# A change to a kernel

A Trainium2 kernel in raw Bass. Each change is traced through the code before it is run; then its result is given, and at the end why.

## The inputs

From the reference program:

~~~python
kernel_name = 'mk_flamingo_gated_d2_seqx_r8_cc2f31'
~~~

The reference program's inputs, by name, type and shape:

~~~text
x: float32 [4, 256, 256]
ctx_512: float32 [4, 256, 64]
g_xattn: float32 [2]
g_ffn: float32 [2]
L0_xattn_Wq: float32 [64, 64]
L0_xattn_Wk: float32 [64, 64]
L0_xattn_gamma_raw: float32 []
L0_ffn_gate_weight: float32 [8, 256]
L0_ffn_gate_up_weights: float32 [8, 352, 256]
L0_ffn_down_weights: float32 [8, 256, 176]
L0_ffn_shared_gate_up: float32 [704, 256]
L0_ffn_shared_down: float32 [256, 352]
L1_xattn_Wq: float32 [2048, 256]
L1_xattn_w_kc_q: float32 [16, 128, 192]
L1_xattn_w_kc_kv: float32 [16, 128, 64]
L1_xattn_W_qr: float32 [16, 192, 64]
L1_xattn_W_kr: float32 [16, 64, 64]
L1_xattn_Wo: float32 [256, 2048]
L1_ffn_gate_w: float32 [256, 16]
L1_ffn_expert_bias: float32 [16]
L1_ffn_shared_gate_w: float32 [256, 128]
L1_ffn_shared_up_w: float32 [256, 128]
L1_ffn_shared_down_w: float32 [128, 256]
L1_ffn_experts_gate_up: float32 [16, 256, 256]
L1_ffn_experts_down: float32 [16, 128, 256]
~~~

## The kernel

This version passes the check below. Parts that the changes do not touch are left out, as marked.

~~~python
from contextlib import ExitStack
import numpy as np
import concourse.bass as bass
from concourse import mybir
F32 = mybir.dt.float32
F32R = mybir.dt.float32r
U32 = mybir.dt.uint32
I32 = mybir.dt.int32
BF16 = mybir.dt.bfloat16
ALU = mybir.AluOpType
ACT = mybir.ActivationFunctionType
AX_X = mybir.AxisListType.X
P = 128
B, S, D = 4, 256, 256
T = B * S
NT = T // P
KD = D // P
NCH = T // 512
C = 64
# ... lines 20 to 25 left out
E1, F1 = 16, 128
NBLK = 2 * T // P + E1 - 1
NGB, NYB = 4, 4
# ... lines 29 to 39 stand in the diff
WC = 2 * 2 * P + D
PW = 2 * D + 2 * CQ + 2 * C + 2 * D
# ... lines 42 to 46 left out
def build(nc, a, out):
    with ExitStack() as ctx:
        def sb(name, shape, dt=F32):
            return ctx.enter_context(nc.sbuf_tensor(name, shape, dt))
        def sem(name):
            return ctx.enter_context(nc.semaphore(name))
        def sems(prefix, *names):
# ... lines 54 to 60 stand in the diff
        iota = sb("iota", [P, E1])
        sel0 = sb("sel0", [E0, P])
        zero = sb("zero", [P, 512], F32R)
        gates = sb("gates", [P, 5])
        tg = sb("tg", [P, 5])
        cc = sb("cc", [P, 4])
        bn = sb("bn", [P, NT, 6])
        mv = sb("mv", [P, NT, 2])
        rstd = sb("rstd", [P, NT])
        var = sb("var", [P, NT])
        root = sb("root", [P, NT])
# ... lines 72 to 77 left out
        rg_h = sb("rg_h", [P, 2, KD, E1], F32R)
        rg_l = sb("rg_l", [P, 2, KD, E1], F32R)
        bias1 = sb("bias1", [P, E1])
        sc = sb("sc", [P, NT, E1])
# ... lines 82 to 88 left out
        idx8 = sb("idx8", [P, NT, 8], U32)
# ... lines 90 to 96 stand in the diff
        raw = [sb(f"ffn_raw{i}", [P, WC]) for i in range(2)]
        wt_h = [sb(f"ffn_w_h{i}", [P, WC], F32R) for i in range(2)]
        wt_l = [sb(f"ffn_w_l{i}", [P, WC], F32R) for i in range(2)]
        silu = [sb(f"silu{i}", [P, 512]) for i in range(2)]
        hid = [sb(f"hid{i}", [P, 512]) for i in range(2)]
        hid_h = [sb(f"hid_h{i}", [P, 512], F32R) for i in range(2)]
        hid_l = [sb(f"hid_l{i}", [P, 512], F32R) for i in range(2)]
        GU = 2 * 2 * P
        with ExitStack() as st:
            def lsb(name, shape, dt=F32):
                return st.enter_context(nc.sbuf_tensor(name, shape, dt))
# ... lines 108 to 122 left out
        with ExitStack() as st:
            def lsb(name, shape, dt=F32):
                return st.enter_context(nc.sbuf_tensor(name, shape, dt))
            cosq = lsb("cosq", [P, JT, S])
            sinq = lsb("sinq", [P, JT, S])
            w_h = [lsb(f"att_w_h{i}", [P, GOFF], F32R) for i in range(2)]
# ... lines 129 to 135 stand in the diff
            rden = lsb("rden", [P, 2, 2])
# ... lines 137 to 140 left out
        with ExitStack() as st:
            def lsb(name, shape, dt=F32):
                return st.enter_context(nc.sbuf_tensor(name, shape, dt))
            cells = lsb("moe_w", [P, E1 * CELL])
            cst = lsb("route_const", [P, NCST])
            ohs = lsb("one_hots", [P, NT, 2, E1])
            chosen = lsb("chosen", [P, NT, E1], BF16)
            wts = lsb("pick_weight", [P, NT, 2])
# ... lines 149 to 170 stand in the diff
            taken = lsb("route_taken", [1, NBLK, E1])
            owner = lsb("route_owner", [1, NBLK])
            first_of = lsb("route_first", [1, NBLK])
# ... lines 174 to 187 stand in the diff
            def __init__(self, eng, name):
                self.eng, self.sem, self.n = eng, sem(name), 0
            def did(self, ins):
                self.n += 1
                ins.then_inc(self.sem, 1)
            def wait(self):
                self.eng.wait_ge(self.sem, self.n)
            def link(self, ins):
                self.did(ins)
                self.wait()
# ... lines 198 to 203 left out
        s_gact, s_rgh, s_rgl, s_zz = sem("gates_activated"), sem("router_h_ready"), sem("router_l_ready"), sem("zero_ready")
# ... lines 205 to 214 left out
        s_wh, s_wl, s_fc = sems("att", "w_h_ready", "w_l_ready", "f_ready")
        s_q, s_cs, s_rp, s_qh, s_ql = sems(
            "q", "done", "cos_sin_ready", "rope_done", "stack_h_ready",
            "stack_l_ready")
        s_sc, s_nm, s_ex, s_rd, s_tr, s_ev = sems(
            "softmax", "scores_done", "max_ready", "exp_ready", "inverse_sum_ready",
            "probs_transposed", "probsT_ready")
# ... lines 222 to 231 stand in the diff
            "moe", "x_transposed", "xT_ready", "gateup_done", "silu_ready", "hidden_ready", "hidden_transposed",
# ... lines 233 to 244 stand in the diff
                for t in range(first, first + 4) if g is None else (first + 2 * g, first + 2 * g + 1):
                    seq.did(nc.vector.bn_stats(bn[:, t, :], x[:, t, :]))
                if g == 0:
                    return
                seq.wait()
# ... lines 250 to 254 left out
            def act_root(self, act):
                assert not self.by_bits
                act.wait_ge(self.var, self.i + 1)
                nc.scalar.activation(root[:, self.tiles], var[:, self.tiles], ACT.Sqrt).then_inc(self.root, 1)
            def scale(self, dve, seq):
                self.invert(dve, seq)
                self.refine(seq)
                self.apply(seq)
# ... lines 263 to 279 left out
            def refine(self, seq):
                r, w, v = rstd[:, self.tiles], root[:, self.tiles], var[:, self.tiles]
                seq.link(nc.vector.tensor_tensor(w, r, r, ALU.mult))
                seq.link(nc.vector.tensor_tensor(w, w, v, ALU.mult))
                seq.link(nc.vector.tensor_scalar(w, w, -0.5, 1.5, ALU.mult, ALU.add))
                seq.did(nc.vector.tensor_tensor(r, r, w, ALU.mult))
            def apply(self, seq):
                seq.wait()
                for t in range(4 * self.hf, 4 * self.hf + 4):
                    ins = nc.vector.tensor_scalar(xn[:, t, :], x[:, t, :], mv[:, t, 0:1], rstd[:, t:t + 1],
# ... lines 290 to 295 stand in the diff
                return bank[self.banks[g]][:].rearrange("p (k n) -> p k n", k=KD), xT_h[:, :, cols], xT_l[:, :, cols]
            def pe_transpose(self, pe):
                for g in range(2):
                    pe.wait_ge(self.ln, 2 * self.i + g + 1)
# ... lines 300 to 306 left out
            def act_high(self, act):
                for g in range(2):
                    b, h, _ = self.views(g)
                    act.wait_ge(self.tr, 2 * self.i + g + 1)
                    nc.scalar.activation(h, b, ACT.Copy).then_inc(self.h, 1)
            def low(self, dve):
                for g in range(2):
                    b, h, lo = self.views(g)
                    dve.wait_ge(self.h, 2 * self.i + g + 1)
                    nc.vector.tensor_tensor(lo, b, h, ALU.subtract).then_inc(self.l, 1)
# ... lines 317 to 319 left out
        first_norm, later_norm = sems("l0_att_norm", *norm_steps[0:3]) + [None] * 3, sems("norm", *norm_steps)
# ... lines 321 to 335 stand in the diff
                self.norm.pe_whole(pe)
                pe.wait_ge(s_rgl, 1)
                ne, cols = self.ne, slice(self.hf * 512, (self.hf + 1) * 512)
                parts = [(xh, rh, k) for xh, rh in ((xT_h, rg_h), (xT_h, rg_l), (xT_l, rg_h)) for k in range(KD)]
                for m, (xh, rh, k) in enumerate(parts):
                    last = nc.tensor.matmul(bank[self.tbank][0:ne, :], rh[:, self.layer, k, 0:ne], xh[:, k, cols],
                                            start=(m == 0), stop=(m == len(parts) - 1))
                last.then_inc(self.lT, 1)
            def act_logits(self, act):
                act.wait_ge(self.lT, self.hf + 1)
                nc.scalar.activation(lgT[0:self.ne, :], bank[self.tbank][0:self.ne, :],
                                     ACT.Copy).then_inc(self.lTc, 1)
            def pe_turn_logits(self, pe):
                pe.wait_ge(self.lTc, self.hf + 1)
                ne = self.ne
                for t in range(4):
                    last = nc.tensor.matmul(bank[self.lbank][:, t * ne:(t + 1) * ne], lgT[0:ne, t * P:(t + 1) * P],
                                            ident[0:ne, 0:ne], start=True, stop=True, is_transpose=True)
                last.then_inc(self.logit, 1)
# ... lines 355 to 395 left out
        def rows_pe(r, pe):
            pe.wait_ge(r.cTc, r.hf + 1)
            nc.tensor.matmul(bank[6][:], sel0[:], combT[:, r.hf * 512:(r.hf + 1) * 512],
                             start=True, stop=True).then_inc(r.row, 1)
        def comb_act(r, act):
            act.wait_ge(r.cT, r.hf + 1)
            nc.scalar.activation(combT[:, r.hf * 512:(r.hf + 1) * 512], bank[r.cbank][0:E0, :],
                                 ACT.Copy).then_inc(r.cTc, 1)
# ... lines 404 to 415 stand in the diff
            for t in range(t0, t0 + 4):
                seq.did(nc.vector.max(top8[:, t, :], sel[:, t, :]))
            seq.wait()
            for t in range(t0, t0 + 4):
                seq.did(nc.vector.max_index(idx8[:, t, :], top8[:, t, :], sel[:, t, :]))
            seq.wait()
            seq.link(nc.vector.tensor_copy(idxf[:, ts, :], idx8[:, ts, 0:2]))
            io = iota[:].unsqueeze(1).broadcast_to([P, 4, E1])
            for j in range(2):
                seq.did(nc.vector.tensor_tensor(ohs[:, ts, j, :], io, idxf[:, ts, j:j + 1].broadcast_to([P, 4, E1]),
                                                ALU.is_equal))
            seq.wait()
# ... lines 428 to 434 stand in the diff
            nc.tensor.matmul(ps[:, 0:4, :], tri[:, 0:P], chosen[:, t0:t0 + 4, :], start=True, stop=False,
                             skip_group_check=True)
            for t in range(t0):
                nc.tensor.matmul(ps[:, 0:5, :], tri[:, P:2 * P], chosen[:, t:t + 1, :].broadcast_to([P, 5, E1]),
                                 start=False, stop=False, skip_group_check=True)
            for t in range(3 + hf):
                last = nc.tensor.matmul(ps[:, t + 1:4 + hf, :], tri[:, P:2 * P],
# ... lines 442 to 454 stand in the diff
            dve.wait_ge(s_cst, 16)
# ... lines 456 to 475 left out
        def owners(seq):
# ... lines 477 to 488 left out
            seq.link(nc.vector.scalar_tensor_tensor(out=row_f[:], in0=owner[:], scalar=float(T), in1=first_of[:],
                                                    op0=ALU.mult, op1=ALU.add))
            seq.did(nc.vector.tensor_scalar(row_at[:], row_f[:], float(E1 * T - P), None, ALU.min))
# ... lines 492 to 527 stand in the diff
            seq.link(nc.vector.tensor_reduce(wts[:].rearrange("p t j -> p (t j)"),
                                             smul[:].rearrange("p t j e -> p (t j) e"), AX_X, ALU.add))
            seq.link(nc.vector.tensor_reduce(wsum[:], wts[:], AX_X, ALU.add))
            seq.link(nc.vector.tensor_scalar(wsum[:], wsum[:], 1e-20, None, ALU.add))
# ... lines 532 to 539 stand in the diff
                self.weights = a[f"w_ffn{layer}"]
                self.raw_g = [sem(f"l{layer}_ffn_raw_gateup{i}_loaded") for i in range(2)]
                self.raw_d = [sem(f"l{layer}_ffn_raw_down{i}_loaded") for i in range(2)]
                (self.wgh, self.wgl, self.wdh, self.wdl, self.gu, self.silu, self.prod, self.hid, self.hh, self.hl,
                 self.down, self.acc) = sems(
# ... lines 545 to 568 left out
            def low_gateup(self, pool, st):
                b = st.b
                pool.wait_ge(self.wgh, st.k + 1)
                nc.gpsimd.tensor_tensor(wt_l[b][:, 0:GU], raw[b][:, 0:GU], wt_h[b][:, 0:GU],
                                        ALU.subtract).then_inc(self.wgl, 1)
            def low_down(self, pool, st):
                b = st.b
                pool.wait_ge(self.wdh, st.k + 1)
                nc.gpsimd.tensor_tensor(wt_l[b][:, GU:WC], raw[b][:, GU:WC], wt_h[b][:, GU:WC],
                                        ALU.subtract).then_inc(self.wdl, 1)
            def split_gateup(self, act, st):
                act.wait_ge(self.raw_g[st.b], st.loads * 16)
                nc.scalar.activation(wt_h[st.b][:, 0:GU], raw[st.b][:, 0:GU], ACT.Copy).then_inc(self.wgh, 1)
            def split_down(self, act, st):
                act.wait_ge(self.raw_d[st.b], st.loads * 16)
                nc.scalar.activation(wt_h[st.b][:, GU:WC], raw[st.b][:, GU:WC], ACT.Copy).then_inc(self.wdh, 1)
# ... lines 585 to 587 left out
            def act_high(self, act, st):
                act.wait_ge(self.hid, st.k + 1)
                nc.scalar.activation(hid_h[st.b][:], hid[st.b][:], ACT.Copy).then_inc(self.hh, 1)
            def hidden(self, dve, st):
# ... lines 592 to 599 left out
                else:
                    nc.vector.tensor_tensor(silu[b][:], silu[b][:], up[:], ALU.mult).then_inc(self.prod, 1)
                    dve.wait_ge(self.prod, st.k + (1 - NSH * (st.hf + 1)))
                    nc.vector.tensor_tensor(hid[b][:], silu[b][:], rows[:, st.hf * 512:(st.hf + 1) * 512],
                                            ALU.mult).then_inc(self.hid, 1)
            def low_on_pool(self, st):
                return self.layer == 0 and st.c < N0 - 1
            def low(self, eng, vec, st):
                eng.wait_ge(self.hh, st.k + 1)
                vec.tensor_tensor(hid_l[st.b][:], hid[st.b][:], hid_h[st.b][:],
# ... lines 610 to 619 stand in the diff
                for j in range(2):
# ... lines 621 to 623 left out
                last.then_inc(self.acc, 1)
# ... lines 625 to 636 left out
            def clear_sum(self, pe, hf):
                if hf:
                    pe.wait_ge(self.acc, hf)
# ... lines 640 to 648 stand in the diff
                    for t in range(4):
# ... lines 650 to 658 stand in the diff
                    sp.wait_ge(self.wgl, c + 1)
# ... lines 660 to 678 left out
            def first_lows(self, pool):
                self.low_gateup(pool, Step(self.n, 0))
                self.low_down(pool, Step(self.n, 0))
                self.low_gateup(pool, Step(self.n, 1))
# ... lines 683 to 695 left out
            def first_splits(self, act):
                self.split_gateup(act, Step(self.n, 0))
                self.split_down(act, Step(self.n, 0))
                self.split_gateup(act, Step(self.n, 1))
# ... lines 700 to 724 left out
        class Step:
# ... lines 726 to 733 left out
            def plus(self, d):
# ... lines 735 to 756 stand in the diff
                n = min(4, NBLK - b)
                _, got = nc.values_load_multi_w_load_instructions(
# ... lines 759 to 761 left out
            def prog_sp(self, sp):
                sp.wait_ge(s_owner, 1)
                row = {}
                for b in range(NBLK):
# ... lines 766 to 774 stand in the diff
                if b >= 2:
# ... lines 776 to 795 left out
            def down(self, pe, b, cell):
                pe.wait_ge(s_mhx, b + 1)
                if b >= 2:
# ... lines 799 to 808 stand in the diff
                    if b < NBLK:
# ... lines 810 to 844 left out
            def hidden(self, dve, b):
                dve.wait_ge(s_ms, b + 1)
                if b >= 2:
# ... lines 848 to 853 stand in the diff
                    dve.wait_ge(s_mdn, b - 1)
                nc.vector.tensor_copy(hmT[b % 2][:], bank[4 + b % 2][:, 0:P]).then_inc(s_mhx, 1)
            def prog_dve(self, dve):
                for b in range(NBLK + 1):
                    if b >= 1:
# ... lines 859 to 864 stand in the diff
# ... lines 865 to 868 left out
                    for t in (2 * g, 2 * g + 1):
                        dve.wait_ge(seq.sem, seq.n - 1)
# ... lines 871 to 888 left out
        ffn1 = Ffn(1, 1, ())
        ffn0_first, ffn1_first, ffn1_second = Step(N0, 0), Step(1, 0), Step(1, 1)
# ... lines 891 to 893 left out
        HN = NT // 2
# ... lines 895 to 915 left out
        NU, LAST_SLOTS = NT, 4
        Q_LOW_AT, LAST_Q_LOW_AT = (7,), ((3,), (1,))
        TURNED, VALUES = 2, 6
# ... lines 919 to 960 left out
        def late_sum(j, b):
            at = NU // 2 * (j - (NPAIR - 2)) + b if isinstance(j, int) else 0
# ... lines 963 to 969 stand in the diff
# ... lines 970 to 984 left out
        with nc.Block() as block:
            @block.sync
            def _(sp):
# ... lines 988 to 1015 left out
                def load_attention():
                    sp.wait_ge(s_upd, B)
                    for b in range(2):
                        sp.wait_ge(s_stored[b], 16 * (NPAIR // 2 - 1))
# ... lines 1020 to 1024 left out
                for b in range(2):
# ... lines 1026 to 1033 stand in the diff
                    for b in range(2):
# ... lines 1035 to 1037 left out
                        sp.wait_ge(s_rp, ii * (4 * JT) + 2 * JT * (b + 1))
                        load_rope_folds(ii * 2 + (b + 2), b)
                        clear_slots(ii * 2 + b)
                sp.wait_ge(s_rp, NPAIR * 2 * JT)
                sp.dma_start(cst[:], a["route"]).then_inc(s_cst, 16)
                sp.dma_start(cells[:], a["w_moe1"]).then_inc(s_cell, 16)
                blocks.prog_sp(sp)
                blocks.finish_sp(sp)
# ... lines 1046 to 1052 stand in the diff
                        ts = slice(HN * hf + 2 * g, HN * hf + 2 * g + 2)
# ... lines 1054 to 1056 left out
                        nc.gpsimd.tensor_tensor(x[:, ts, :], x[:, ts, :], xn[:, ts, :], ALU.add).then_inc(s_x1, 1)
# ... lines 1058 to 1062 left out
                def low_part(i, b, m):
                    cols = slice(m * WSTEP, (m + 1) * WSTEP)
                    pool.wait_ge(s_wh, i * WPARTS + (m + 1))
                    nc.gpsimd.tensor_tensor(w_l[b][:, cols], w_raw[b][:, cols], w_h[b][:, cols],
                                            ALU.subtract).then_inc(s_wl, 1)
                def slot(n, lap):
                    m = lap.weights(n)
                    if m is not None:
                        low_part(lap.i + 1, 1 - lap.b, m)
# ... lines 1072 to 1080 stand in the diff
                def fold(i):
# ... lines 1082 to 1279 left out
                q_step(0, 0, 4)
# ... lines 1281 to 1300 stand in the diff
            @block.scalar
            def _(act):
                for c in range(NCH):
                    act.wait_ge(s_ct, c + 1)
                    nc.scalar.activation(ctxT[:, c * 512:(c + 1) * 512], bank[c][0:C, :],
                                         ACT.Copy).then_inc(s_ctc, 1)
# ... lines 1307 to 1430 left out
                ffn0.prog_act(act, {1: lambda: rows_act(route[0][0], act),
# ... lines 1432 to 1435 left out
                                    2 * N0 - 6: lambda: first_high_parts(1)},
# ... lines 1437 to 1460 stand in the diff
# ... lines 1461 to 1610 left out
                def add(j, b):
                    dve.wait_ge(s_y, j * 4 + (b + 1))
                    nc.vector.scalar_tensor_tensor(
                        out=x[:, 2 * b:2 * b + 2, :], in0=bank[sum_bank(j, b)][:].rearrange("p (t d) -> p t d", t=2),
                        scalar=tg[:, 1:2], in1=x[:, 2 * b:2 * b + 2, :],
                        op0=ALU.mult, op1=ALU.add).then_inc(s_xa, 1)
# ... lines 1617 to 1654 left out
                cos_sin(0, 5)
# ... lines 1656 to 1680 stand in the diff
                dve.wait_ge(ffn1.acc, 2)
# ... lines 1682 to 1685 left out
    return np.repeat(np.sin(f), 2, axis=-1).astype(np.float32), np.repeat(np.cos(f), 2, axis=-1).astype(np.float32)
def constants():
# ... lines 1688 to 1699 left out
    tri = np.concatenate([np.triu(np.ones((P, P), np.float32), 1), np.ones((P, P), np.float32)], axis=1)
# ... lines 1701 to 1713 stand in the diff
        "cosq": pack(cq.T), "sinq": pack(sq_m), "trigk": trigk,
    }
def layouts(v):
    g = {}
    tiles = lambda t: t.reshape(NT, P, -1).transpose(1, 0, 2)
# ... lines 1719 to 1731 left out
    down = v["L0_ffn_down_weights"].transpose(0, 2, 1).reshape(P, R0, D)
# ... lines 1733 to 1758 left out
        pr.append(np.concatenate([w for m in cut for w in m] + kr, axis=1))
# ... lines 1760 to 1773 left out
~~~

## The check

Each version is built for the chip and then run in the instruction-level simulator with its race detector on. The run must end, and the outputs must be finite and agree with the reference within bounds. A version can fail by a data race, a semaphore race, a deadlock, NaN or inf, wrong values, a read of memory that it has not written, or a refusal by the build. The simulator fills memory that was never written with NaN and refuses most reads of bytes that still belong to an earlier tile.

## Change 1, to the kernel above

~~~diff
--- before.py
+++ after.py
@@ -29,11 +29,11 @@
 CLEARS = 8
 CELL = 2 * 2 * P + D
 SKIP = 4096
-C_THR, C_TRI, C_STEP, C_SUB = 0, 8, 264, 264 + NBLK + 1
+C_THR, C_TRI, C_SUB = 0, 8, 264
 C_CAP = C_SUB + NBLK
-C_VAL = C_CAP + E1
-C_LANE = C_VAL + 32
-NCST = C_LANE + P
+C_ID = C_CAP + E1
+NCST = C_ID + 2 * NT
+XW = D + 1
 H, KH, CQ, R = 16, 128, 192, 64
 NPAIR = H // 2
 JT = 2 * CQ // P
@@ -54,7 +54,8 @@
             return [sem(f"{prefix}_{n}") for n in names]
         bank = [ctx.enter_context(nc.psum_tensor(f"bank{i}", [P, 512], F32)) for i in range(8)]
         x = sb("x", [P, NT, D])
-        xn = sb("xn", [P, NT, D])
+        xn_id = sb("xn", [P, NT, XW])
+        xn = xn_id[:, :, 0:D]
         xT_h = sb("xT_h", [P, KD, T], F32R)
         xT_l = sb("xT_l", [P, KD, T], F32R)
         ident = sb("ident", [P, P])
@@ -90,7 +91,7 @@
         idxf = sb("idxf", [P, NT, 2])
         comb = sb("comb", [P, NT, E0])
         tri = sb("route_tri", [P, 2 * P], BF16)
-        blank = sb("blank", [P, D])
+        blank = sb("blank", [P, XW])
         combT = sb("combT", [E0, T])
         lgT = sb("lgT", [E1, 512])
         rows = sb("rows", [P, T])
@@ -129,7 +130,8 @@
             w_l = [lsb(f"att_w_l{i}", [P, GOFF], F32R) for i in range(2)]
             qr = [lsb(f"qr{i}", [P, 2, 512]) for i in range(2 * JT)]
             gap = lsb("att_gap", [P, 6144 - JT * 1024])
-            fo = [lsb(f"att_f{i}", [P, D]) for i in range(2)]
+            fo = [None, lsb("att_f1", [P, D])]
+            fo[0] = lsb("att_f0", [P, D])
             qs = [[lsb(f"qs{i}_{h}", [P, T], F32R) for h in range(2)] for i in range(2)]
             negm = lsb("negm", [P, 2, 2])
             den = lsb("den", [P, 2, 2])
@@ -149,22 +151,14 @@
             wsum = lsb("pick_weight_sum", [P, NT])
             cmp_n = lsb("route_cmp", [P, E1, 8])
             nblk = lsb("route_nblk", [P, E1])
-            umul = lsb("route_umul", [P, E1, E1])
             base = lsb("route_base", [P, E1])
-            off = lsb("route_off", [P, E1])
             capv = lsb("route_capv", [P, NT, E1])
-            slotv = lsb("route_slotv", [P, NT, E1])
             smul = lsb("route_smul", [P, NT, 2, E1])
             slot_u = lsb("route_slot_at", [P, 2 * NT], U32)
             slot_of = lsb("route_slot", [P, 2 * NT])
-            reach = lsb("route_reach", [P, 2 * NT, NBLK + 1])
-            in_blk = lsb("route_in_blk", [P, 2 * NT, NBLK])
-            blk_val = lsb("route_blk_val", [P, 2 * NT, 2, NBLK], BF16)
-            blk_of = lsb("route_blk", [P, 2 * NT])
-            lane = lsb("route_lane", [P, 2 * NT])
-            spread = lsb("route_spread", [P, 2 * NT, P], BF16)
-            past = lsb("route_past", [P, NBLK])
-            rows_f = lsb("route_rows_f", [P, NBLK])
+            route_gap = lsb("route_gap", [P, 560])
+            xb = lsb("moe_xn_second", [P, NT, XW])
+            umul = lsb("route_umul", [P, E1, E1])
             rows_u = lsb("route_rows", [P, NBLK], U32)
             ends = lsb("route_ends", [1, E1])
             below = lsb("route_below", [1, NBLK, E1])
@@ -174,14 +168,14 @@
             row_f = lsb("route_row_f", [1, NBLK])
             cell_at = lsb("route_cell_at", [1, NBLK], I32)
             row_at = lsb("route_row_at", [1, NBLK], I32)
-            xg = [lsb(f"moe_x{i}", [P, D]) for i in range(NGB)]
+            xg = [lsb(f"moe_x{i}", [P, XW]) for i in range(NGB)]
             xgT = [lsb(f"moe_xT{i}", [P, KD, P]) for i in range(2)]
             sil = [lsb(f"moe_silu{i}", [P, F1]) for i in range(2)]
             hm = [lsb(f"moe_hid{i}", [P, F1]) for i in range(2)]
             hmT = [lsb(f"moe_hidT{i}", [P, P]) for i in range(2)]
             ysb = [lsb(f"moe_y{i}", [P, D]) for i in range(NYB)]
             yback = [xn, lsb("moe_back", [P, NT, D])]
-        xn2 = nc.dram_tensor("xn_slots", (E1 * T, D), F32, kind="Internal").ap()
+        xn2 = nc.dram_tensor("xn_slots", (E1 * T, XW), F32, kind="Internal").ap()
         y2 = nc.dram_tensor("y_rows", (2 * T, D), F32, kind="Internal").ap()
         folds = nc.dram_tensor("folds", (NPAIR, P, FW), F32, kind="Internal").ap()
         class Seq:
@@ -222,10 +216,10 @@
         s_pn = [sem(f"softmax_probs{h}_ready") for h in range(2)]
         s_av, s_c, s_y, s_xa = sems(
             "values", "done", "ready", "projected", "added")
-        s_cst, s_cell, s_clr, s_xsc = sems(
-            "moe", "route_const_loaded", "w_loaded", "slots_cleared", "x_scattered")
-        s_chosen, s_rank, s_slot, s_spread, s_rows, s_owner, s_row_of = sems(
-            "moe_route", "chosen", "ranked", "slots_ready", "spread", "rows_summed", "owner_ready", "rows_ready")
+        s_cst, s_cell, s_clr = sems("moe", "route_const_loaded", "w_loaded", "slots_cleared")
+        s_xsc = [sem(f"moe_x_scattered{q}") for q in range(4)]
+        s_chosen, s_rank, s_slot, s_ids, s_second, s_owner, s_row_of = sems(
+            "moe_route", "chosen", "ranked", "slots_ready", "ids_ready", "second_rows_ready", "owner_ready", "row_read")
         s_xg = [sem(f"moe_x{i}_loaded") for i in range(NGB)]
         s_ysc = [sem(f"moe_y{i}_scattered") for i in range(NYB)]
         s_mt, s_mx, s_mgu, s_ms, s_mh, s_mht, s_mhx, s_mdn, s_my = sems(
@@ -233,12 +227,14 @@
             "hiddenT_ready", "down_done", "y_ready")
         s_back = [sem(f"moe_back{i}_loaded") for i in range(NT // 2)]
         s_fin = sem("moe_added")
+        s_shift = sem("norm_shift_ready")
         class Norm:
             def __init__(self, sems_of, i, hf, banks, roots):
                 self.i, self.hf, self.banks = i, hf, banks
                 self.by_bits, self.roots = roots is None, roots
                 self.var, self.root, self.ln, self.tr, self.h, self.l = sems_of
                 self.tiles = slice(4 * hf, 4 * hf + 4)
+                self.shift = s_shift
             def stats(self, seq, g=None):
                 seq.wait()
                 first = 4 * self.hf
@@ -290,6 +286,17 @@
                                                   ALU.subtract, ALU.mult)
                     if t % 2:
                         ins.then_inc(self.ln, 1)
+            def act_apply(self, act):
+                act.wait_ge(self.shift, 1)
+                for t in range(4 * self.hf, 4 * self.hf + 4):
+                    ins = nc.scalar.activation(xn[:, t, :], x[:, t, :], ACT.Identity, bias=root[:, t:t + 1],
+                                               scale=rstd[:, t:t + 1])
+                    if t % 2:
+                        ins.then_inc(self.ln, 1)
+            def shifts(self, seq):
+                seq.wait()
+                nc.vector.scalar_tensor_tensor(out=root[:, self.tiles], in0=mv[:, self.tiles, 0], scalar=-1.0,
+                                               in1=rstd[:, self.tiles], op0=ALU.mult, op1=ALU.mult).then_inc(self.shift, 1)
             def views(self, g):
                 t0 = 4 * self.hf + 2 * g
                 cols = slice(t0 * P, (t0 + 2) * P)
@@ -321,15 +328,15 @@
         n_l0att = [Norm(first_norm, hf, hf, None, hf + 1) for hf in range(2)]
         n_ffn0 = [Norm(later_norm, hf, hf, ((5, 6), (6, 7))[hf], (1, None)[hf]) for hf in range(2)]
         n_att = [Norm(later_norm, 2 + hf, hf, (6, 7), (None, 2)[hf]) for hf in range(2)]
-        n_ffn1 = [Norm(later_norm, 4 + hf, hf, (0, 1) if hf == 0 else (6, 7), 3 + hf) for hf in range(2)]
-        route_sems = [sems("l0_route", "logitsT_done", "logitsT_ready", "logits_done", "activated", "shifted", "comb_ready", "comb_transposed",
-                           "combT_ready", "rows_done", "rows_ready"),
-                      sems("l1_route", "logitsT_done", "logitsT_ready", "logits_done", "activated") + [None] * 6]
+        n_ffn1 = [Norm(later_norm, 4 + hf, hf, (0, 1) if hf == 0 else (6, 7), (3, None)[hf]) for hf in range(2)]
+        route_sems = sems("l0_route", "logitsT_done", "logitsT_ready", "logits_done", "activated", "shifted", "comb_ready",
+                          "comb_transposed", "combT_ready", "rows_done", "rows_ready")
+        s_logit1, s_sigmoid1 = sems("l1_route", "logits_done", "scores_ready")
         class Router:
             def __init__(self, layer, hf, norm, tbank, lbank, cbank=None):
                 self.layer, self.hf, self.norm, self.tbank, self.lbank, self.cbank = layer, hf, norm, tbank, lbank, cbank
                 self.ne = (E0, E1)[layer]
-                self.lT, self.lTc, self.logit, self.act, self.shift, self.comb, self.cT, self.cTc, self.row, self.rowc = route_sems[layer]
+                self.lT, self.lTc, self.logit, self.act, self.shift, self.comb, self.cT, self.cTc, self.row, self.rowc = route_sems
                 self.ts = slice(4 * hf, 4 * hf + 4)
                 self.lg = bank[lbank][:, 0:4 * self.ne].rearrange("p (t e) -> p t e", e=self.ne)
             def pe_logits(self, pe):
@@ -404,12 +411,27 @@
         def rows_act(r, act):
             act.wait_ge(r.row, r.hf + 1)
             nc.scalar.activation(rows[:, r.hf * 512:(r.hf + 1) * 512], bank[6][:], ACT.Copy).then_inc(r.rowc, 1)
-        def route1_act(r, act):
-            act.wait_ge(r.logit, r.hf + 1)
-            nc.scalar.activation(sc[:, r.ts, :], r.lg, ACT.Sigmoid).then_inc(r.act, 1)
-        def choose1(r, dve, seq):
-            ts, t0 = r.ts, 4 * r.hf
-            dve.wait_ge(r.act, r.hf + 1)
+        def logits1(hf):
+            return bank[2][:, hf * 2 * 4 * E1:(hf * 2 + 1) * 4 * E1].rearrange("p (t e) -> p t e", e=E1)
+        def logits1_pe(pe, hf):
+            norm, first = n_ffn1[hf], True
+            for n, xp, rg in ((norm.h, xT_h, rg_h), (None, xT_h, rg_l), (norm.l, xT_l, rg_h)):
+                for g in range(2):
+                    if n is not None:
+                        pe.wait_ge(n, 2 * norm.i + g + 1)
+                    for t in (2 * g, 2 * g + 1):
+                        for k in range(KD):
+                            last = nc.tensor.matmul(logits1(hf)[:, t, :], xp[:, k, (4 * hf + t) * P:(4 * hf + t + 1) * P],
+                                                    rg[:, 1, k, :], start=first, stop=xp is xT_l and k == KD - 1,
+                                                    skip_group_check=True)
+                            first = False
+            last.then_inc(s_logit1, 1)
+        def route1_act(act, hf):
+            act.wait_ge(s_logit1, hf + 1)
+            nc.scalar.activation(sc[:, 4 * hf:4 * hf + 4, :], logits1(hf), ACT.Sigmoid).then_inc(s_sigmoid1, 1)
+        def choose1(hf, dve, seq):
+            ts, t0 = slice(4 * hf, 4 * hf + 4), 4 * hf
+            dve.wait_ge(s_sigmoid1, hf + 1)
             dve.wait_ge(s_rg, 48)
             seq.link(nc.vector.tensor_tensor(sel[:, ts, :], sc[:, ts, :],
                                              bias1[:].unsqueeze(1).broadcast_to([P, 4, E1]), ALU.add))
@@ -428,7 +450,7 @@
             nc.vector.tensor_tensor(chosen[:, ts, :], ohs[:, ts, 0, :], ohs[:, ts, 1, :],
                                     ALU.add).then_inc(s_chosen, 1)
         ranks = [bank[2][:, 4 * E1:8 * E1].rearrange("p (t e) -> p t e", e=E1),
-                 bank[7][:, 0:5 * E1].rearrange("p (t e) -> p t e", e=E1)]
+                 bank[2][:, 12 * E1:17 * E1].rearrange("p (t e) -> p t e", e=E1)]
         def rank_pe(pe, hf):
             pe.wait_ge(s_chosen, hf + 1)
             ps, t0 = ranks[hf], 4 * hf
@@ -442,13 +464,6 @@
                                         chosen[:, t0 + t:t0 + t + 1, :].broadcast_to([P, 3 + hf - t, E1]),
                                         start=False, stop=(t == 2 + hf), skip_group_check=True)
             last.then_inc(s_rank, 1)
-        def rows_pe1(pe):
-            pe.wait_ge(s_spread, 1)
-            for c in range(2 * NT):
-                last = nc.tensor.matmul(bank[6][:, 0:2 * NBLK], spread[:, c, :],
-                                        blk_val[:, c, :, :].rearrange("p v b -> p (v b)"),
-                                        start=(c == 0), stop=(c == 2 * NT - 1))
-            last.then_inc(s_rows, 1)
         def slots(dve, seq, hf):
             ts = slice(4 * hf, 4 * hf + 4)
             dve.wait_ge(s_rank, hf + 1)
@@ -492,36 +507,6 @@
             seq.link(nc.vector.tensor_scalar(cell_at[:], owner[:], float(E1 - 1), float(CELL), ALU.min,
                                              ALU.mult))
             nc.vector.tensor_copy(owner[:], row_f[:]).then_inc(s_owner, 1)
-        def place(dve, seq):
-            seq.link(nc.vector.scalar_tensor_tensor(out=off[:], in0=base[:], scalar=float(P),
-                                                    in1=cst[:, C_CAP:C_CAP + E1], op0=ALU.mult, op1=ALU.subtract))
-            seq.link(nc.vector.tensor_tensor(slotv[:], capv[:], off[:].unsqueeze(1).broadcast_to([P, NT, E1]),
-                                             ALU.add))
-            seq.link(nc.vector.tensor_tensor(smul[:], ohs[:], slotv[:].unsqueeze(2).broadcast_to([P, NT, 2, E1]),
-                                             ALU.mult))
-            seq.link(nc.vector.tensor_reduce(slot_of[:], smul[:].rearrange("p t j e -> p (t j) e"), AX_X, ALU.add))
-            seq.link(nc.vector.tensor_tensor(
-                reach[:], slot_of[:].unsqueeze(2).broadcast_to([P, 2 * NT, NBLK + 1]),
-                cst[:, C_STEP:C_STEP + NBLK + 1].unsqueeze(1).broadcast_to([P, 2 * NT, NBLK + 1]), ALU.is_ge))
-            seq.did(nc.vector.tensor_reduce(blk_of[:], reach[:, :, 1:NBLK + 1], AX_X, ALU.add))
-            seq.link(nc.vector.tensor_tensor(in_blk[:], reach[:, :, 0:NBLK], reach[:, :, 1:NBLK + 1],
-                                             ALU.subtract))
-            seq.did(nc.vector.tensor_tensor(
-                blk_val[:], in_blk[:].unsqueeze(2).broadcast_to([P, 2 * NT, 2, NBLK]),
-                cst[:, C_VAL:C_VAL + 4 * NT].rearrange("p (c v) -> p c v", v=2).unsqueeze(3).broadcast_to(
-                    [P, 2 * NT, 2, NBLK]), ALU.mult))
-            seq.link(nc.vector.scalar_tensor_tensor(out=lane[:], in0=blk_of[:], scalar=-float(P), in1=slot_of[:],
-                                                    op0=ALU.mult, op1=ALU.add))
-            nc.vector.tensor_tensor(
-                spread[:], cst[:, C_LANE:C_LANE + P].unsqueeze(1).broadcast_to([P, 2 * NT, P]),
-                lane[:].unsqueeze(2).broadcast_to([P, 2 * NT, P]), ALU.is_equal).then_inc(s_spread, 1)
-        def rows_of(dve, seq):
-            hi, lo = bank[6][:, 0:NBLK], bank[6][:, NBLK:2 * NBLK]
-            dve.wait_ge(s_rows, 1)
-            seq.did(nc.vector.tensor_scalar(past[:], lo, 0.0, float(SKIP), ALU.is_equal, ALU.mult))
-            seq.link(nc.vector.tensor_scalar(rows_f[:], hi, float(P), -1.0, ALU.mult, ALU.add))
-            seq.link(nc.vector.tensor_tensor(rows_f[:], rows_f[:], lo, ALU.add))
-            nc.vector.tensor_tensor(rows_u[:], rows_f[:], past[:], ALU.add).then_inc(s_row_of, 1)
         def pick_weights(seq):
             seq.link(nc.vector.tensor_tensor(smul[:], ohs[:], sc[:].unsqueeze(2).broadcast_to([P, NT, 2, E1]),
                                              ALU.mult))
@@ -532,8 +517,7 @@
             seq.link(nc.vector.reciprocal(wsum[:], wsum[:]))
             seq.link(nc.vector.tensor_scalar(wsum[:], wsum[:], tg[:, 3:4], None, ALU.mult))
             seq.link(nc.vector.tensor_tensor(wts[:], wts[:], wsum[:].unsqueeze(2).broadcast_to([P, NT, 2]), ALU.mult))
-        route = [[Router(0, 0, n_ffn0[0], 5, 6, 7), Router(0, 1, n_ffn0[1], 7, 6, 7)],
-                 [Router(1, 0, n_ffn1[0], 1, 2), Router(1, 1, n_ffn1[1], 7, 6)]]
+        route = [[Router(0, 0, n_ffn0[0], 5, 6, 7), Router(0, 1, n_ffn0[1], 7, 6, 7)]]
         class Ffn:
             def __init__(self, layer, n, loops):
                 self.layer, self.n, self.loops = layer, n, loops
@@ -610,10 +594,11 @@
                                         ALU.subtract).then_inc(self.hl, 1)
             def add(self, dve, st):
                 dve.wait_ge(self.down, st.k + 1)
-                for t in range(4):
+                for j in range(2):
+                    t = 4 * st.hf + 2 * j
                     last = nc.vector.scalar_tensor_tensor(
-                        out=x[:, 4 * st.hf + t, :], in0=bank[4 + t // 2][:, (t % 2) * D:(t % 2 + 1) * D],
-                        scalar=tg[:, 3:4], in1=x[:, 4 * st.hf + t, :], op0=ALU.mult, op1=ALU.add)
+                        out=x[:, t:t + 2, :], in0=bank[4 + j][:].rearrange("p (t d) -> p t d", t=2),
+                        scalar=tg[:, 3:4], in1=x[:, t:t + 2, :], op0=ALU.mult, op1=ALU.add)
                 last.then_inc(self.acc, 1)
             def add_sum(self, dve, hf):
                 dve.wait_ge(self.down, self.n * (hf + 1))
@@ -640,9 +625,16 @@
                 for j in range(2):
                     nc.tensor.matmul(bank[4 + j][:], zero[:, 0:P], zero[:], start=True, stop=False,
                                      skip_group_check=True)
+            def pe_down_whole(self, pe, st):
+                if st.k:
+                    pe.wait_ge(self.acc, st.k)
+                pe.wait_ge(self.hid, st.k + 1)
+                for t in range(4):
+                    last = nc.tensor.matmul(bank[4 + t // 2][:, (t % 2) * D:(t % 2 + 1) * D],
+                                            hid[st.b][:, t * P:(t + 1) * P], raw[st.b][:, GU:WC],
+                                            start=(t % 2 == 0), stop=True, skip_group_check=True)
+                last.then_inc(self.down, 1)
             def pe_down(self, pe, st):
-                if self.layer == 1 and (st.loop or st.k):
-                    pe.wait_ge(self.acc, st.k)
                 pe.wait_ge(self.wdl, st.k + 1)
                 for hp, wps in ((hid_h, (wt_h, wt_l)), (hid_l, (wt_h,))):
                     pe.wait_ge(self.hh if hp is hid_h else self.hl, st.k + 1)
@@ -650,9 +642,7 @@
                         for wp in wps:
                             last = nc.tensor.matmul(bank[4 + t // 2][:, (t % 2) * D:(t % 2 + 1) * D],
                                                     hp[st.b][:, t * P:(t + 1) * P], wp[st.b][:, GU:WC],
-                                                    start=(self.layer == 1 and t % 2 == 0 and hp is hid_h
-                                                           and wp is wt_h),
-                                                    stop=(hp is hid_l), skip_group_check=True)
+                                                    start=False, stop=(hp is hid_l), skip_group_check=True)
                 last.then_inc(self.down, 1)
             def prog_sp(self, sp, hooks):
                 for c in range(2):
@@ -735,22 +725,29 @@
                 return Step(self.n, self.c + d, self.ii)
         class Blocks:
             def place(self, pool, hf):
-                pool.wait_ge(s_clr, 16 * CLEARS)
+                if hf == 0:
+                    pool.wait_ge(s_clr, 16 * CLEARS)
+                    pool.wait_ge(s_cst, 16)
+                    for rows_j, j in ((xn_id, 0), (xb, 1)):
+                        nc.gpsimd.tensor_copy(rows_j[:, :, D:XW],
+                                              cst[:, C_ID + j * NT:C_ID + (j + 1) * NT].unsqueeze(2)).then_inc(s_ids, 1)
+                    pool.wait_ge(s_ids, 2)
+                pool.wait_ge(s_second, 2 * hf + 2)
                 pool.wait_ge(s_slot, hf + 1)
                 for t in range(4 * hf, 4 * hf + 4):
                     for c in (2 * t, 2 * t + 1):
                         nc.gpsimd.indirect_dma_start(
-                            xn2, bass.IndirectOffsetOnAxis(ap=slot_u[:, c:c + 1], axis=0), xn[:, t, :], None,
-                            bounds_check=E1 * T - 1, oob_is_err=False).then_inc(s_xsc, 16)
+                            xn2, bass.IndirectOffsetOnAxis(ap=slot_u[:, c:c + 1], axis=0), (xn_id, xb)[c % 2][:, t, :], None,
+                            bounds_check=E1 * T - 1, oob_is_err=False).then_inc(s_xsc[c // 4], 16)
             def scatter(self, pool, b):
                 pool.wait_ge(s_my, b + 1)
+                pool.wait_ge(s_row_of, b + 1)
                 nc.gpsimd.indirect_dma_start(
                     y2, bass.IndirectOffsetOnAxis(ap=rows_u[:, b:b + 1], axis=0), ysb[b % NYB][:], None,
                     bounds_check=2 * T - 1, oob_is_err=False).then_inc(s_ysc[b % NYB], 16)
             def prog_pool(self, pool):
                 self.place(pool, 0)
                 self.place(pool, 1)
-                pool.wait_ge(s_row_of, 1)
                 for b in range(NBLK):
                     self.scatter(pool, b)
             def values(self, eng, at, b, top):
@@ -766,9 +763,11 @@
                     if b % 4 == 0:
                         row.update(self.values(mybir.EngineType.SP, row_at, b, E1 * T - P))
                     if b == 0:
-                        sp.wait_ge(s_xsc, 16 * 2 * NT)
+                        for q in range(4):
+                            sp.wait_ge(s_xsc[q], 16 * 4)
                     if b >= NGB:
                         sp.wait_ge(s_mt, b - NGB + 1)
+                        sp.wait_ge(s_row_of, b - NGB + 1)
                     sp.dma_start(xg[b % NGB][:], xn2[bass.ds(row[b], P), :]).then_inc(s_xg[b % NGB], 16)
             def turn(self, pe, b):
                 pe.wait_ge(s_xg[b % NGB], 16 * (b // NGB + 1))
@@ -799,10 +798,16 @@
                     pe.wait_ge(s_my, b - 1)
                 nc.tensor.matmul(bank[6 + b % 2][:, 0:D], hmT[b % 2][:], cells[:, bass.ds(cell + GU, D)],
                                  start=True, stop=True).then_inc(s_mdn, 1)
+            def warm(self, pe):
+                for q, count in ((2, 12), (3, 6)):
+                    pe.wait_ge(s_xsc[q], 16 * 4)
+                    for _ in range(count):
+                        nc.tensor.matmul(bank[7][:], zero[:, 0:P], zero[:], start=True, stop=True)
             def prog_pe(self, pe):
                 pe.wait_ge(s_cell, 16)
                 pe.wait_ge(s_owner, 1)
                 cell = self.values(mybir.EngineType.PE, cell_at, 0, (E1 - 1) * CELL)
+                self.warm(pe)
                 self.turn(pe, 0)
                 self.turn(pe, 1)
                 for b in range(NBLK + 2):
@@ -848,6 +853,9 @@
                     dve.wait_ge(s_mht, b - 1)
                 nc.vector.tensor_tensor(hm[b % 2][:], sil[b % 2][:], bank[2 + b % 2][:, F1:2 * F1],
                                         ALU.mult).then_inc(s_mh, 1)
+            def row(self, dve, b):
+                dve.wait_ge(s_xg[b % NGB], 16 * (b // NGB + 1))
+                nc.vector.tensor_copy(rows_u[:, b:b + 1], xg[b % NGB][:, D:XW]).then_inc(s_row_of, 1)
             def hidden_turned(self, dve, b):
                 dve.wait_ge(s_mht, b + 1)
                 if b >= 2:
@@ -859,6 +867,7 @@
                         self.hidden_turned(dve, b - 1)
                     if b < NBLK:
                         self.hidden(dve, b)
+                        self.row(dve, b)
             def combine(self, dve, seq):
                 for g in range(NT // 2):
                     dve.wait_ge(s_back[g], 32)
@@ -963,7 +972,7 @@
             return (0, 1, 1, 1, 1, 1, 1, 3)[at] if at > 0 else 0
         def sum_bank(j, b):
             at = NU // 2 * (j - (NPAIR - 2)) + b if isinstance(j, int) else 0
-            return (3, 0, 3, 0, 3, 0, 3, 2)[at] if at > 0 else 3
+            return (3, 0, 3, 0, 3, 0, 3, 4)[at] if at > 0 else 3
         def bank_of(i, n):
             return FIRST_BANKS.get((i, n), n % 2) if isinstance(i, int) else n % 2
         def run_laps(slot, eng, last):
@@ -1026,8 +1035,8 @@
                     sp.sem_inc(s_g[b], 16)
                 def clear_slots(i):
                     sp.dma_start(xn2.rearrange("(c p n) d -> c p n d", c=CLEARS, p=P)[i],
-                                 blank[:].unsqueeze(1).broadcast_to([P, E1 * T // P // CLEARS, D])).then_inc(s_clr, 16)
-                sp.wait_ge(s_zz, 2)
+                                 blank[:].unsqueeze(1).broadcast_to([P, E1 * T // P // CLEARS, XW])).then_inc(s_clr, 16)
+                sp.wait_ge(s_zz, 3)
                 for i in range(NPAIR - 2, CLEARS):
                     clear_slots(i)
                 with sp.Fori(0, (NPAIR - 2) // 2) as ii:
@@ -1046,7 +1055,8 @@
             @block.gpsimd
             def _(pool):
                 nc.gpsimd.memset(hid[0][:], 0.0).then_inc(s_zz, 1)
-                nc.gpsimd.memset(blank[:], 0.0).then_inc(s_zz, 1)
+                nc.gpsimd.memset(blank[:, 0:D], 0.0).then_inc(s_zz, 1)
+                nc.gpsimd.memset(blank[:, D:XW], float(SKIP)).then_inc(s_zz, 1)
                 def add_norm(hf):
                     for g in range(2):
                         pool.wait_ge(n_l0att[hf].ln, 2 * hf + g + 1)
@@ -1072,9 +1082,9 @@
                 pool.wait_ge(ffn0.hl, 1)
                 ffn0.prog_pool(pool, {N0 + 6: lambda: low_part(0, 0, 0), N0 + 7: lambda: low_part(0, 0, 1),
                                       2 * N0 - 5: lambda: low_part(1, 1, 0), 2 * N0 - 4: lambda: low_part(1, 1, 1)})
-                ffn1.first_lows(pool)
+                for st in (ffn1_first, ffn1_second):
+                    ffn1.low_gateup(pool, st)
                 run_laps(slot, pool, {})
-                ffn1.low_down(pool, ffn1_second)
                 blocks.prog_pool(pool)
             @block.tensor
             def _(pe):
@@ -1281,20 +1291,19 @@
                 rope_step(0, 0, 1, 0)
                 q_step(0, 0, 5)
                 pe.wait_ge(s_cs, 10)
-                run_laps(slot, pe, {3: lambda: n_ffn1[0].pe_transpose(pe)})
-                route[1][0].pe_logits(pe)
-                route[1][0].pe_turn_logits(pe)
+                run_laps(slot, pe, {})
+                n_ffn1[0].pe_transpose(pe)
+                logits1_pe(pe, 0)
                 ffn1.gateup(pe, ffn1_first)
+                rank_pe(pe, 0)
                 n_ffn1[1].pe_transpose(pe)
-                rank_pe(pe, 0)
-                route[1][1].pe_logits(pe)
-                route[1][1].pe_turn_logits(pe)
+                logits1_pe(pe, 1)
                 pe.wait_ge(s_slot, 1)
                 rank_pe(pe, 1)
+                ffn1.pe_down_whole(pe, ffn1_first)
+                pe.wait_ge(s_owner, 1)
                 ffn1.gateup(pe, ffn1_second)
-                ffn1.pe_down(pe, ffn1_first)
-                rows_pe1(pe)
-                ffn1.pe_down(pe, ffn1_second)
+                ffn1.pe_down_whole(pe, ffn1_second)
                 pe.wait_ge(ffn1.hid, 2)
                 pe.wait_ge(ffn1.acc, 2)
                 blocks.prog_pe(pe)
@@ -1437,24 +1446,32 @@
                               {0: lambda: comb_act(route[0][0], act), N0 + 2: second_rows})
                 def split_first_tile():
                     act.wait_ge(ffn0.down, 2 * N0)
-                    ffn1.first_splits(act)
-                    ffn1.split_down(act, ffn1_second)
+                    for st in (ffn1_first, ffn1_second):
+                        ffn1.split_gateup(act, st)
                 act.sem_inc(s_ev, 1)
                 act.sem_inc(s_c, 1)
                 n_att[1].act_root(act)
                 n_att[1].act_high(act)
                 split_first_tile()
                 q_high(0, 0, 0)
-                run_laps(slot, act, {2: lambda: n_ffn1[0].act_root(act), 3: lambda: n_ffn1[0].act_high(act)})
-                n_ffn1[1].act_root(act)
-                route[1][0].act_logits(act)
-                route1_act(route[1][0], act)
+                def table(func):
+                    nc.scalar.activation(root[:, 0:1], tg[:, 0:1], func)
+                def second_rows_copy(hf):
+                    for g in range(2):
+                        ts = slice(4 * hf + 2 * g, 4 * hf + 2 * g + 2)
+                        act.wait_ge(n_ffn1[hf].ln, 2 * n_ffn1[hf].i + g + 1)
+                        nc.scalar.activation(xb[:, ts, 0:D], xn[:, ts, :], ACT.Copy).then_inc(s_second, 1)
+                run_laps(slot, act, {})
+                n_ffn1[0].act_root(act)
+                n_ffn1[0].act_high(act)
+                second_rows_copy(0)
+                route1_act(act, 0)
+                n_ffn1[1].act_apply(act)
                 n_ffn1[1].act_high(act)
-                route[1][1].act_logits(act)
-                route1_act(route[1][1], act)
+                second_rows_copy(1)
+                route1_act(act, 1)
                 for k in (ffn1_first, ffn1_second):
                     ffn1.act_silu(act, k)
-                    ffn1.act_high(act, k)
                 blocks.prog_act(act)
             @block.vector
             def _(dve):
@@ -1656,25 +1673,23 @@
                 def norm_for_ffn():
                     dve.wait_ge(s_xa, (NPAIR - 1) * B + 3)
                     n_ffn1[0].stats(seq)
-                run_laps(slot, dve, {1: norm_for_ffn, 2: lambda: n_ffn1[0].scale(dve, seq), 3: lambda: n_ffn1[0].low(dve)})
+                run_laps(slot, dve, {1: norm_for_ffn, 3: lambda: n_ffn1[0].scale(dve, seq)})
+                n_ffn1[0].low(dve)
                 dve.wait_ge(s_xa, NPAIR * B + 1)
-                dve.wait_ge(s_rp, NPAIR * 2 * JT)
                 n_ffn1[1].stats(seq)
-                n_ffn1[1].scale(dve, seq)
-                choose1(route[1][0], dve, seq)
+                choose1(0, dve, seq)
+                n_ffn1[1].invert(dve, seq)
+                slots(dve, seq, 0)
+                n_ffn1[1].refine(seq)
+                n_ffn1[1].shifts(seq)
                 n_ffn1[1].low(dve)
-                slots(dve, seq, 0)
-                choose1(route[1][1], dve, seq)
+                choose1(1, dve, seq)
                 slots(dve, seq, 1)
                 compact(dve, seq)
+                owners(seq)
                 ffn1.hidden(dve, ffn1_first)
-                owners(seq)
-                ffn1.low(dve, nc.vector, ffn1_first)
-                place(dve, seq)
+                ffn1.add(dve, ffn1_first)
                 ffn1.hidden(dve, ffn1_second)
-                ffn1.add(dve, ffn1_first)
-                rows_of(dve, seq)
-                ffn1.low(dve, nc.vector, ffn1_second)
                 ffn1.add(dve, ffn1_second)
                 pick_weights(seq)
                 blocks.prog_dve(dve)
@@ -1701,13 +1716,9 @@
     cst = np.zeros((P, NCST), np.float32)
     cst[:, C_THR:C_THR + 8] = np.arange(8) * P
     cst[:, C_TRI:C_TRI + E1 * E1] = np.tril(np.ones((E1, E1), np.float32), -1).reshape(1, -1)
-    cst[:, C_STEP:C_STEP + NBLK + 1] = np.arange(NBLK + 1) * P
     cst[:, C_SUB:C_SUB + NBLK] = np.arange(NBLK)
     cst[:, C_CAP:C_CAP + E1] = np.arange(E1) * T
-    t, j = np.arange(2 * NT) // 2, np.arange(2 * NT) % 2
-    cst[:, C_VAL:C_VAL + 4 * NT:2] = NT * j + t
-    cst[:, C_VAL + 1:C_VAL + 4 * NT:2] = 1 + np.arange(P)[:, None]
-    cst[:, C_LANE:C_LANE + P] = np.arange(P)
+    cst[:, C_ID:C_ID + 2 * NT] = np.arange(P)[:, None] + P * np.arange(2 * NT)[None, :]
     return {
         "tri": tri, "route": cst,
         "ident": np.eye(P, dtype=np.float32), "iota": np.arange(E1, dtype=np.float32), "sel0": sel0,
~~~

### Trace

1. Hunks in order.
- Constants: C_SUB=264, C_CAP=295, C_ID=311, NCST=327, XW=257.
- `xn` becomes a view of `xn_id` [P,8,257]; `blank` grows to 257.
- `fo` order swaps. The place/spread buffers go; `route_gap` (560) and `xb` [P,8,257] arrive; `umul` moves behind them.
- `xg` and `xn2` rows become 257 wide.
- Semaphores: four `s_xsc`, plus `s_ids`, `s_second`, `s_shift`; `s_spread` and `s_rows` go.
- Norm gains `act_apply` and `shifts`.
- Layer 1 logits go straight to bank 2 (`logits1`), and `ranks[1]` moves from bank 7 to bank 2.
- `add` merges two tiles per instruction. `pe_down_whole` reads `hid` and `raw` directly.
- Blocks: `place`, `scatter`, `row`, `warm`. `sum_bank` ends in 4, not 2.
- Clears now wait `s_zz` 3. The Pool, PE, ACT and DVE tails are reordered, and the DVE `s_rp` wait is gone.
- `constants` gains ids.

2. Constants. `cst` column C_ID+j*8+t holds p+128*(8j+t), which is j*T plus the token. The removed code gave P*(NT*j+t)+p, the same row. Unused slots carry 4096, above `bounds_check=2*T-1`, so they are skipped. NCST=311+16=327 fits. The values agree.

3. `blank` and clears. Three memsets each increment `s_zz`, and SP waits for 3. Both sides of the clearing DMA are 257 wide. Nothing is left unwritten there.

4. Bank 2 occupancy. logits1(0) takes columns 0-63, ranks[0] 64-127, logits1(1) 128-191, ranks[1] 192-271. Can a later start damage an earlier group? The first matmul of each group clears bits, not data. In logits1 only the first matmul has `start=first` True, so t=1..3 find clear bits and overwrite at k=0, then k=1 adds. Each group is complete before the next start, so the arithmetic holds.

5. Bank 2 collisions. rank_pe(0) waits `s_chosen` 1, which follows `s_sigmoid1`, so ACT's read is finished. DVE then reads ranks[0] in slots(0); may PE already write logits1(1)? PE needs `norm.h` of half 1, hence its transposes, hence `ln` 11. That comes from `act_apply`, which waits `s_shift`, and DVE issues `shifts` after slots(0) and after `seq.wait()`. Ordered. rank_pe(1) follows `s_chosen` 2, behind the second sigmoid. gateup of the second step comes after `s_owner`, so slots(1) has finished with bank 2.

6. `act_apply`. `shifts` writes root = -mean*rstd after `seq.wait()`, and Identity computes x*rstd + root, equal to (x-mean)*rstd. The bias is a [P,1] operand, which is legal. `ln` 11 and 12 now come from ACT, but ACT has already waited `ln` 10 in second_rows_copy(0), so the increments keep one order. second_rows_copy(1) waits for ACT's own increments. Sound.

7. Removed DVE `s_rp` wait. Moe offsets in floats: cells 0-12288, cst to about 12616, ohs to 12872, then the small buffers to about 13536, gap to 14096, xb to 16152. In the attention stack, cosq and sinq take 1536, four weight buffers 4*GOFF, qr 6144, att_gap 3072, then fo1, fo0 and qs. GOFF is left out. With GOFF=768 att_gap spans 10752-13824, so ohs..slot_of sit in it, and the 560-float gap steps over fo1, making `xb` overlap fo0 and qs[0]. The sizing points that way, but the omitted constant prevents certainty.

8. `xb` writes. The ACT copies come after ACT's laps and after `ln` 9, behind DVE's first adds for pair 7, so earlier PE readers of pair 6 are done. The id column is different. Pool runs `pool.wait_ge(s_clr, 16 * CLEARS)`, `pool.wait_ge(s_cst, 16)`, then writes `rows_j[:, :, D:XW]` of xb. Only afterwards does it reach `s_second`. `s_cst` comes from SP after `s_rp` reaches NPAIR*2*JT, meaning the last ropes are done, not the last scores or values. If xb lies on qs[0] or fo0, a PE read may be outstanding. Pool's own laps wait only for `s_wh`, so this remains a possible race.

9. Down projection of ffn1. Previously `split_down` waited `self.raw_d[st.b], st.loads * 16`, wrote wt_h and incremented `wdh`; `low_down` waited `wdh` and incremented `wdl`; PE waited `wdl`. That chain carried the DMA completion to PE. Now ACT's split_first_tile calls only `split_gateup` for both steps, and Pool calls only `low_gateup`. `pe_down_whole` reads `raw[st.b][:, GU:WC]` as the moving operand.

10. Which waits precede that read? For k=0: `self.hid` 1. For k=1: `self.acc` 1 and `self.hid` 2. `hid` comes from DVE's gate/up product, whose weights rest on `raw_g`. ACT waits `raw_g[0]` and `raw_g[1]` only. The down columns 512-767 arrive on the separate semaphores `l1_ffn_raw_down{i}_loaded`, and their printed wait sits only in `split_down`, no longer called for layer 1.

11. Could an SP ordering substitute? Later SP DMAs such as `s_cst` and the cells are waited on, but the Trainium skill's DMA page states that completion is not FIFO per issuing engine. The load lines are left out; no printed wait restores `raw_d`. In elapsed time the bytes probably arrive long before, so values may well be right, but the read is unordered.

12. Remaining places. `row` waits `s_xg` before copying to `rows_u`; `scatter` waits `s_row_of` b+1. SP's reuse of xg[b%4] waits both `s_mt` and `s_row_of` at b-3, so block 4 needs 1 and block 30 needs 27: correct. DVE runs `row(b)` right after hidden(b), whose own work already required xg, so no cycle. `s_xsc[c//4]` gets four increments of 16 each, matching 16*4. `warm` writes bank 7, whose half 1 transpose was read before `l` was satisfied. `add` with j covers tiles 4hf+2j and the next, matching bank 4+j halves.

13. Weighing. Numerics, bank 2 and block handshakes hold. The strongest fault is the PE read of `raw` down columns with no wait on `raw_d`, unordered on every schedule the printed lines allow. Second is Pool's early id write into `xb`. Both point to the race detector. The forecast is a data race, with residual doubt over an omitted wait.

Verdict before the run: it fails with a data race (chance of passing: 22 in 100).

### Result

The version passed the check.

## Why change 1 passed

A near version failed with a semaphore race:

~~~text
SemaphoreRace: PE (I-3616) waits for semaphore $166 moe_x_scattered >= 176, which can be met by Pool (I-822) (incremented it to 16), Pool (I-825) (incremented it to 32), Pool (I-828) (incremented it to 48), Pool (I-831) (incremented it to 64), Pool (I-834) (incremented it to 80), Pool (I-837) (incremented it to 96), Pool (I-840) (incremented it to 112), Pool (I-843) (incremented it to 128), Pool (I-848) (incremented it to 144), Pool (I-851) (incremented it to 160), Pool (I-854) (incremented it to 176) and also by Pool (I-837) (incremented it to 96), Pool (I-840) (incremented it to 112), Pool (I-843) (incremented it to 128), Pool (I-848) (incremented it to 144), Pool (I-851) (incremented it t [cut]
~~~

From that version to this one:

~~~diff
--- before.py
+++ after.py
@@ -217,6 +217,6 @@
         s_av, s_c, s_y, s_xa = sems(
             "values", "done", "ready", "projected", "added")
-        s_cst, s_cell, s_clr, s_xsc = sems(
-            "moe", "route_const_loaded", "w_loaded", "slots_cleared", "x_scattered")
+        s_cst, s_cell, s_clr = sems("moe", "route_const_loaded", "w_loaded", "slots_cleared")
+        s_xsc = [sem(f"moe_x_scattered{q}") for q in range(4)]
         s_chosen, s_rank, s_slot, s_ids, s_second, s_owner, s_row_of = sems(
             "moe_route", "chosen", "ranked", "slots_ready", "ids_ready", "second_rows_ready", "owner_ready", "row_read")
@@ -739,5 +739,5 @@
                         nc.gpsimd.indirect_dma_start(
                             xn2, bass.IndirectOffsetOnAxis(ap=slot_u[:, c:c + 1], axis=0), (xn_id, xb)[c % 2][:, t, :], None,
-                            bounds_check=E1 * T - 1, oob_is_err=False).then_inc(s_xsc, 16)
+                            bounds_check=E1 * T - 1, oob_is_err=False).then_inc(s_xsc[c // 4], 16)
             def scatter(self, pool, b):
                 pool.wait_ge(s_my, b + 1)
@@ -764,5 +764,6 @@
                         row.update(self.values(mybir.EngineType.SP, row_at, b, E1 * T - P))
                     if b == 0:
-                        sp.wait_ge(s_xsc, 16 * 2 * NT)
+                        for q in range(4):
+                            sp.wait_ge(s_xsc[q], 16 * 4)
                     if b >= NGB:
                         sp.wait_ge(s_mt, b - NGB + 1)
@@ -799,7 +800,7 @@
                                  start=True, stop=True).then_inc(s_mdn, 1)
             def warm(self, pe):
-                for n in range(11, 2 * NT + 1):
-                    pe.wait_ge(s_xsc, 16 * n)
-                    for _ in range(4):
+                for q, count in ((2, 12), (3, 6)):
+                    pe.wait_ge(s_xsc[q], 16 * 4)
+                    for _ in range(count):
                         nc.tensor.matmul(bank[7][:], zero[:, 0:P], zero[:], start=True, stop=True)
             def prog_pe(self, pe):
~~~

The change adds `warm`, where PE waits on scatter progress while Pool's scatters are still in flight. Sixteen scatters signal through `.then_inc(s_xsc[c // 4], 16)`, so each of the four semaphores receives exactly four increments. Both SP and PE wait for `16 * 4` = 64, the complete total. No other scatter can stand in for a missing one.

The near version put all sixteen on one `s_xsc`, and `warm` waited for `16 * n` from n = 11. The message names the first such wait, `>= 176`. I-822 to I-854 are the first eleven scatters, but a second list starting at I-837 also reaches the value. That list is cut, so the later scatters it must include are only likely. SP's old wait for all 256 was a complete total and is not the wait named.

The deciding rule, for DMAs in flight on one semaphore: an increment that a wait did not count must be ordered after the wait or after the increments that it counted. The Trainium skill's DMA page supports it: two DMAs in flight that share a semaphore can fill each other's count. In the near version `warm` only guarded matmuls on `zero`, so the fault was in the handshake rather than in scattered data.

Elsewhere, bank 2 stays safe because `shifts` follows `slots(dve, seq, 0)`.

On a chip. No chip run of this version is shown, and a pass in the simulator leaves that open.

The trace in hindsight. Steps 9 and 10 describe the printed lines correctly; step 11 went wrong. From "no printed wait restores `raw_d`" it concluded that the read was unordered. The passing run reports no race on `raw[st.b][:, GU:WC]`. The loads and part of `hidden` are not printed, so the most those steps could support was an open question.

Step 13's "unordered on every schedule" was therefore unsupported. Step 8's second fault, Pool's id write into `xb`, is not in the passing version as far as the checker sees. Its overlap rested on an assumed GOFF.

Step 12 visited the decisive place but checked only that "four increments of 16 each" match `16*4`. It never asked whether a wait falls below a semaphore's total while several scatters are outstanding. `c // 4` over c = 0 to 15, against both waits, would have shown that none does.

To carry over. When a change makes an engine wait on the progress of several DMAs in flight, check that each increment that a wait does not count is ordered after the wait or after the increments that it counts; in the groups of four here no increment is left uncounted. An intermediate count on a shared semaphore can be met by later DMAs that are ordered after neither.
